# Macaron transformer layer: mixture-of-experts half-steps before and after causal self-attention

A Trainium2 kernel in Tile, and a series of changes to it. Each change is traced through the code, then its result is given.

The kernel adds a half-step feed-forward (a shared expert and two of eight routed experts per token), then self-attention, then a second half-step feed-forward to the rows in `xs`. `send` scatters normalized rows from GpSimd into `dispatched` in HBM, grouped by expert, and `experts` walks pairs of 128-row blocks through `load`, `turn_rows`, `gate_up`, `turn_hidden` and `down`, with `load` running `AHEAD` = 3 pairs in front and the calls in `beside[s]` issued at the end of each step. `down` scatters the results into `returned`, from which `fetch` reads them back so that they can be weighted and added to `xs`. In the second feed-forward the blocks are split into SOON, filled by the first three batches alone, and REST, which also needs the last batch. Semaphores follow from the order in which the code writes and reads each tile, except where `apart` declares accesses independent and `after` adds a wait by hand.

## The inputs

The reference program's inputs, by name, type and shape:

~~~text
L0_attn_x: float32 [4, 512, 256]
L0_attn_Wqkv: float32 [256, 768]
L0_attn_bqkv: float32 [768]
L0_attn_Wo: float32 [256, 256]
L0_attn_bo: float32 [256]
L0_ffn_gate_w: float32 [8, 256]
L0_ffn_shared_wg: float32 [352, 256]
L0_ffn_shared_wu: float32 [352, 256]
L0_ffn_shared_wd: float32 [256, 352]
L0_ffn_exp_wg: float32 [8, 176, 256]
L0_ffn_exp_wu: float32 [8, 176, 256]
L0_ffn_exp_wd: float32 [8, 256, 176]
~~~

## The kernel

This version passes the check below. Parts that the changes do not touch are left out, as marked.

~~~python
from contextlib import ExitStack
import concourse.bass as bass
import concourse.tile as tile
from concourse import mybir
from concourse.masks import make_causal_mask, make_identity, make_lower_triangular
from concourse._compat import with_exitstack
F32 = mybir.dt.float32
I32 = mybir.dt.int32
U32 = mybir.dt.uint32
PE = mybir.EngineType.PE
SP = mybir.EngineType.SP
AF = mybir.ActivationFunctionType
ALU = mybir.AluOpType
AX = mybir.AxisListType
PSUM = bass.MemoryType.PSUM
DRAM = bass.MemoryType.DRAM
P = 128
B = 4
S = 512
D = 256
NT = S // P
KD = D // P
H = 16
HD = 16
NG = 4
NH = 2
E = 8
FE = 176
FS = 352
NC = 3
G2 = 2 * FE
FR = FE - P
HP = P // 2
T = B * S
W = D + 16
ROWS = T + P
PADROW = E * ROWS
ALL = T * 2 // P + E - 1
EARLY = ((B - 1) * S * 2 - E * (P - 1) + P - 1) // P
FIRST, LAST = range(2)
NBS = [ALL, EARLY, ALL - EARLY]
WHOLE, SOON, REST = range(3)
MIXED = (B - 1) * S * 2 // P + E - 1 - EARLY
LAYER = [FIRST, LAST, LAST]
NB = max(NBS)
EPS = 1e-5
SCALE = 2.5
MASKED = -10000.0
DROP = -1e30
BIG = 3e38
def rows_of(c):
    return min(P, FS - c * P)
@with_exitstack
def macaron(ctx: ExitStack, tc: tile.TileContext, x_in, wqkv_in, bqkv_in, wo_in, bo_in, gate_in,
            swg_in, swu_in, swd_in, egu_in, ewd_in, out):
    nc = tc.nc
    const = ctx.enter_context(tc.tile_pool(name="const", bufs=1))
    work = ctx.enter_context(tc.tile_pool(name="work", bufs=2))
    dram = ctx.enter_context(tc.tile_pool(name="dram", bufs=1, space=DRAM))
    ps = ctx.enter_context(tc.tile_pool(name="ps", bufs=2, space=PSUM))
    ctx.enter_context(tc.manual_schedule())
    def bank(name, tag, bufs=3):
        return ps.tile([P, S], F32, tag=tag, name=name, bufs=bufs)
    def dense(name):
        return bank(name, "dense", 2)
    xs = [const.tile([P, NT, D], F32, name=f"x{b}") for b in range(B)]
    def load_x(b, eng):
        eng.dma_start(out=xs[b], in_=x_in[b].rearrange("(n p) d -> p n d", p=P))
    wsg = const.tile([P, KD, FS + E], F32, name="wsg")
    gw = wsg[:, :, FS:FS + E]
    wsu = const.tile([P, KD, FS], F32, name="wsu")
    wsd = const.tile([P, NC, D], F32, name="wsd")
    wgu = const.tile([P, KD, E * G2], F32, name="wgu")
    wd = const.tile([P, 2, E * D], F32, name="wd")
    wqkv = const.tile([P, KD, 3 * D], F32, name="wqkv")
    wo = const.tile([P, KD, D], F32, name="wo")
    bv = const.tile([P, D], F32, name="bv")
    bo = const.tile([P, D], F32, name="bo")
    bqk = const.tile([P, 2, NH], F32, name="bqk")
# ... lines 80 to 93 left out
    nc.sync.dma_start(out=wqkv, in_=wqkv_in.rearrange("(k p) n -> p k n", p=P))
    nc.sync.dma_start(out=wo, in_=wo_in.rearrange("(k p) n -> p k n", p=P))
    nc.sync.dma_start(out=bv, in_=bqkv_in[2 * D:3 * D].partition_broadcast(P))
    nc.sync.dma_start(out=bo, in_=bo_in.partition_broadcast(P))
    with nc.allow_non_contiguous_dma(reason="512 biases, once"):
        nc.sync.dma_start(out=bqk, in_=bqkv_in[0:2 * D].rearrange("(s h p) -> p s h", s=2, h=NH))
    ident = const.tile([P, P], F32, name="ident")
    make_identity(nc, ident)
    power = const.tile([P, NT], F32, name="power")
    nc.vector.memset(power, -0.5)
    desc = const.tile([P, E], F32, name="desc")
    for e in range(E):
        nc.vector.memset(desc[:, e:e + 1], float(E - e))
    triangle = const.tile([P, S], F32, name="triangle")
    nc.gpsimd.memset(triangle, 0.0)
    make_causal_mask(nc, triangle[:, S - P:S], mask_val=DROP)
    later = const.tile([P, P], F32, name="later")
    make_lower_triangular(nc, later, val=1.0, diag=False)
    ones = const.tile([P, P], F32, name="ones")
    nc.gpsimd.memset(ones, 1.0)
    nfloor = const.tile([P, NT], F32, name="nfloor")
    nc.gpsimd.memset(nfloor, -MASKED)
    nc.gpsimd.affine_select(
        out=nfloor, in_=nfloor, compare_op=ALU.not_equal, fill=BIG,
        base=-(S - 1), pattern=[[P, NT]], channel_multiplier=1,
    )
    def numbers(pool, name, pattern, base=0, channel=0):
        t = pool.tile([P] + [n for _, n in pattern], F32, name=name)
        nc.gpsimd.iota(t, pattern=pattern, base=base, channel_multiplier=channel,
                       allow_small_or_imprecise_dtypes=True)
        return t
    token = numbers(const, "token", [[P, B * NT]], channel=1)
    first_row = numbers(const, "first_row", [[0, NT], [ROWS, E]])
    filled = numbers(const, "filled", [[P, T // P]])
    base = const.tile([P, 2 * E], F32, name="base")
    change = const.tile([P, 2 * E], F32, name="change")
    nc.gpsimd.memset(change[:, 2 * E - 1:2 * E], 0.0)
    need2 = const.tile([P, 2 * E], F32, name="need2")
    block = numbers(const, "block", [[1, NB]])
    block_row = numbers(const, "block_row", [[P, NB]])
    blank = const.tile([P, W], F32, name="blank")
    nc.gpsimd.memset(blank, 0.0)
    nc.gpsimd.iota(blank[:, D:D + 1], pattern=[[0, 1]], base=T, channel_multiplier=1,
                   allow_small_or_imprecise_dtypes=True)
    nc.gpsimd.memset(blank[:, D + 1:D + 2], -1.0)
    ticked = const.tile([1, 1], F32, name="ticked")
    warm = const.tile([P, 1], F32, name="warm")
    nc.scalar.activation(warm, ones[:, 0:1], AF.Exp)
    dispatched, returned = {}, {}
    for g in (FIRST, LAST):
        dispatched[g] = dram.tile([PADROW + P, W], F32, name=f"dispatched{g}")
        returned[g] = dram.tile([2 * T, D], F32, name=f"returned{g}")
    va = const.tile([P, NT, H, 32], F32, name="va")
    spread = [const.tile([P, NT, 4, 32], F32, name=f"spread{v}") for v in range(2)]
    own = const.tile([P, 2], F32, name="own")
    extra = const.tile([P, 2], F32, name="extra")
    qscale = const.tile([P, 2], F32, name="qscale")
    qbias = const.tile([P, 2, NH], F32, name="qbias")
    kbias = const.tile([P, 2, NH], F32, name="kbias")
    def blanks():
        nc.gpsimd.memset(va, 0.0)
        nc.gpsimd.memset(va[:, :, :, 0:1], 1.0)
        for v in range(2):
            nc.gpsimd.memset(spread[v], 0.0)
    def constants():
        blocks = ident.rearrange("p (r c) -> p r c", c=32)
        for v in range(2):
            nc.vector.tensor_reduce(own[:, v:v + 1], blocks[:, :, 16 * v:16 * v + 16], AX.XY, ALU.add)
            at0 = 16 * (1 - v)
            nc.vector.tensor_reduce(extra[:, v:v + 1], blocks[:, :, at0:at0 + 1], AX.XY, ALU.add)
        nc.vector.tensor_scalar(qscale, extra, -0.25, 0.25, ALU.mult, ALU.add)
        for v in range(2):
            nc.vector.tensor_scalar(qbias[:, v], bqk[:, 0], qscale[:, v:v + 1], None, ALU.mult)
            nc.vector.tensor_scalar(
                kbias[:, v], bqk[:, 1], own[:, v:v + 1], extra[:, v:v + 1], ALU.mult, ALU.add
            )
    stats, roots, shifts, normed = {}, {}, {}, {}
    def measure(b, tiles=range(NT)):
        if tiles[0] == 0:
            stats[b] = work.tile([P, NT, 2], F32, tag="mv", name="mv", bufs=4)
        for t in tiles:
            st = work.tile([P, 6], F32, tag="st", name="st", bufs=4)
            nc.vector.bn_stats(st, xs[b][:, t, :])
            nc.vector.bn_aggr(stats[b][:, t, :], st)
    def root(b):
        rs = work.tile([P, NT], F32, tag="rs", name="rs", bufs=4)
        nc.gpsimd.tensor_scalar(rs, stats[b][:, :, 1], EPS, None, ALU.add)
        nc.gpsimd.tensor_tensor(rs, rs, power, ALU.pow)
        roots[b] = rs
    def offset(b):
        shift = work.tile([P, NT], F32, tag="nmr", name="nmr", bufs=4)
        nc.vector.scalar_tensor_tensor(shift, stats[b][:, :, 0], -1.0, roots[b], ALU.mult, ALU.mult)
        shifts[b] = shift
    def scale(b, tiles=range(NT), pool=None):
        if tiles[0] == 0:
            normed[b] = (pool or work).tile([P, NT, W], F32, tag="xn", name="xn", bufs=4 if pool else 2)
        for t in tiles:
            nc.scalar.activation(
                normed[b][:, t, 0:D], xs[b][:, t, :], AF.Identity,
                bias=shifts[b][:, t:t + 1], scale=roots[b][:, t:t + 1],
            )
    def transposed(src, k, dst):
        pt = dense("pt")
        for t in range(NT):
            nc.tensor.transpose(pt[:, t * P:(t + 1) * P], src[:, t, k * P:(k + 1) * P], ident)
        nc.scalar.copy(dst[:, k, :], pt)
    rowsT, counts, gates, tops = {}, {}, {}, {}
    moves = [[], []]
    backs = [[], []]
    SYNC = mybir.DependencyInfo(mybir.DependencyClass.Sync, mybir.DependencyReason.DATA)
    def apart(group, members, ins):
        tc.declare_no_dep(ins, group=group, reason="distinct rows")
        tc.add_to_no_dep_group(group, ins)
        members.append(ins)
    def tick():
        nc.gpsimd.memset(ticked, 0.0)
    def after(ins, others):
        for o in others:
            tc.add_manual_dep(ins, o.name, SYNC, reason="rows written through indices")
    def small(tag, shape=(P, NT, E), pool=None):
        if pool:
            return pool.tile(list(shape), F32, tag=f"{tag}w", name=tag)
        return work.tile(list(shape), F32, tag=tag, name=tag)
    def over(v, n):
        return v.unsqueeze(2).to_broadcast([P, n, E])
    def logits(bs, b, half):
        if b == bs[0] and half == 0:
            pl = dense("pl")[:, 0:len(bs) * NT * E]
            tops[bs] = {"pl": pl.rearrange("p (t e) -> p t e", e=E)}
        pl = tops[bs]["pl"]
        for t in (2 * half, 2 * half + 1):
            for k in range(KD):
                nc.tensor.matmul(
                    pl[:, bs.index(b) * NT + t, :],
                    lhsT=rowsT[b][:, k, t * P:(t + 1) * P], rhs=gw[:, k, :],
                    start=(k == 0), stop=(k == KD - 1),
                )
    RIDERS = (0, B - 2, B - 1)
    AT = FS - (NC - 1) * P
    riding, lent = {}, []
    def free_tile(name):
        return lent[0].tile([P, NT, D], F32, tag="at", name=name)[:, 0:2].rearrange("p t d -> p (t d)")
    def ride(b, gs):
        if b == 0:
            lT = lent[0].tile([P, 2, H, 1 + HD], F32, tag="behind", name="lT")
            lT = lT.rearrange("p a h d -> p (a h d)")[:, 0:S]
        elif b == B - 2:
            lT = free_tile("lT")
        else:
            lT = lent[1].tile([P, S], F32, name="lT")
        riding[b] = lT
        nc.scalar.copy(lT[AT:AT + E], gs[AT:AT + E])
    def alight(b):
        pl = dense("pl")[:, 0:NT * E].rearrange("p (t e) -> p t e", e=E)
        lT = riding.pop(b)
        for t in range(NT):
            nc.tensor.transpose(pl[:, t], lT[AT:AT + E, t * P:(t + 1) * P], ident[AT:AT + E, AT:AT + E])
        tops[(b,)] = {"pl": pl}
    def sigmoid(bs, i, pool=None):
        r = tops[bs]
        if i == 0:
            r["sc"] = small("r_sc", (P, len(bs) * NT, E), pool)
            nc.vector.tensor_scalar(r["sc"], r["pl"], -80.0, None, ALU.max)
            nc.scalar.activation(r["sc"], r["sc"], AF.Exp, scale=-1.0)
        else:
            nc.vector.tensor_scalar(r["sc"], r["sc"], 1.0, None, ALU.add)
            nc.vector.reciprocal(r["sc"], r["sc"])
    def top(bs, n, pool=None):
        r, nt = tops[bs], len(bs) * NT
        if n == 0:
# ... lines 264 to 266 left out
        else:
            src = small("r_rest", (P, nt, E), pool)
            nc.vector.scalar_tensor_tensor(src, r["hot"][:, 0], -4.0, r["sc"], ALU.mult, ALU.add)
        m = r["best"][:, n]
        nc.vector.tensor_reduce(m, src, AX.X, ALU.max)
        eq = small("r_eq", (P, nt, E), pool)
        nc.vector.tensor_tensor(eq, src, over(m, nt), ALU.is_equal)
        nc.vector.tensor_tensor(eq, eq, desc.unsqueeze(1).to_broadcast([P, nt, E]), ALU.mult)
        km = r[n] = small(f"r_km{n}", (P, nt), pool)
        nc.vector.tensor_reduce(km, eq, AX.X, ALU.max)
# ... lines 277 to 286 left out
    def count(group, b):
        if b == 0:
            counts[group] = const.tile([P, B * NT + 1, E], F32, name=f"counts{group}")
            nc.vector.memset(counts[group][:, 0], 0.0)
        cum = counts[group]
        for t in range(NT):
            n = b * NT + t
            nc.vector.tensor_tensor(cum[:, n + 1], cum[:, n], tops[b]["both"][:, t], ALU.add)
    def label(b):
        xn = normed[b]
        nc.gpsimd.memset(xn[:, :, D + 2:W], 0.0)
        nc.gpsimd.tensor_copy(xn[:, :, D], token[:, NT * b:NT * (b + 1)])
        nc.gpsimd.tensor_copy(xn[:, :, D + 1], tops[b]["first"])
    def rank(group, b):
# ... lines 301 to 313 left out
        at = r["at"] = work.tile([P, 2, NT], U32, tag="r_at", name="r_at")
        nc.vector.tensor_copy(at, dest)
    def gate(group, b):
        best = tops[b]["best"]
        den = small("r_den", (P, NT))
        nc.vector.scalar_tensor_tensor(den, best[:, 0], 1e-20, best[:, 1], ALU.add, ALU.add)
        rec = small("r_rec", (P, NT))
        nc.vector.reciprocal(rec, den)
        g = work.tile([P, 2, NT], F32, tag="gate", name="gate", bufs=B + 1)
        nc.vector.scalar_tensor_tensor(
            g, best, 0.5 * SCALE, rec.unsqueeze(1).to_broadcast([P, 2, NT]), ALU.mult, ALU.mult
        )
        gates[group, b] = g
    def send(group, b, i):
        t, n = i // 2, i % 2
        at = tops[b]["at"]
        tick()
        ins = nc.gpsimd.indirect_dma_start(
            out=dispatched[group][:], out_offset=bass.IndirectOffsetOnAxis(ap=at[:, n, t:t + 1], axis=0),
            in_=normed[b][:, t, :], in_offset=None,
        ).ins
        apart(f"moved{group}", moves[group], ins)
        if group == LAST and b == B - 1:
            apart("late", [], ins)
    def value(ap, engine, top):
        return nc.values_load(
            ap, engines=[engine], min_val=0, max_val=top,
            skip_runtime_bounds_check_because="the table is made from counts that add up to the tokens",
        )
    tables, arrived = {}, []
    def plan(run, pool=None):
# ... lines 345 to 347 left out
        def small(name, shape, dt=F32, keep=False):
            if pool or keep:
                return (pool or work).tile(list(shape), dt, tag=f"p_{name}{run}", name=f"p_{name}", bufs=1)
            n = shape[1] * (shape[2] if len(shape) > 2 else 1)
            lo, used[0] = used[0], used[0] + n
            t = spare[:, lo:lo + n]
            return t.rearrange("p (a b) -> p a b", b=shape[2]) if len(shape) > 2 else t
# ... lines 355 to 357 left out
            def padded(rows):
                ins = nc.sync.dma_start(out=dispatched[group][rows, :], in_=blank).ins
                apart(f"moved{group}", moves[group], ins)
                if run == REST:
                    apart("late", [], ins)
# ... lines 363 to 368 left out
        def blocks(name, first, op):
            more = small(f"more{name}", (P, E, tiles))
            nc.vector.tensor_tensor(
                more, total.unsqueeze(2).to_broadcast([P, E, tiles]),
                filled[:, first:first + tiles].unsqueeze(1).to_broadcast([P, E, tiles]), op,
            )
            need = small(f"need{name}", (P, E))
            nc.vector.tensor_reduce(need, more, AX.X, ALU.add)
            return need
# ... lines 378 to 422 left out
        if run == SOON:
            nc.vector.tensor_scalar(end, end, float(nb), None, ALU.min)
            nc.vector.tensor_copy(base[:, 0:1], end[:, 0:1])
            nc.vector.tensor_tensor(base[:, 1:E], end[:, 1:E], end[:, 0:E - 1], ALU.subtract)
# ... lines 427 to 431 left out
    def experts(fp, runs, beside):
        pairs = [(r, list(range(j, min(j + 2, NBS[r])))) for r in runs for j in range(0, NBS[r], 2)]
        AHEAD = 3
        xbs, wrs, ids, xTs, hTs = {}, {}, {}, {}, {}
        hbs = [fp.tile([P, 3, P], F32, name=f"hb{i}") for i in range(2)]
        for hb in hbs:
            nc.vector.memset(hb[:, 1], 0.0)
        def load(p):
            g, js = pairs[p]
            xb = fp.tile([P, 2, W], F32, tag="xb", name="xb", bufs=5)
# ... lines 442 to 448 left out
            if len(js) > 1:
                wr = wrs[p] = fp.tile([P, D], F32, tag="wr", name="wr", bufs=AHEAD + 4)
                o = value(tables[g][2][0:1, js[1]:js[1] + 1], SP, (E - 1) * D)
                nc.sync.dma_start(out=wr[HP:HP + FR], in_=ewd_in[P:FE, bass.ds(o, D)])
        def turn_rows(p):
            g, js = pairs[p]
            xb, n, j = xbs.pop(p), len(js), js[0]
            pt = bank("xt", "b").rearrange("p (i k q) -> p i k q", i=2, k=KD)
            for i in range(n):
                for k in range(KD):
                    nc.tensor.transpose(pt[:, i, k], xb[:, i, k * P:(k + 1) * P], ident)
            xT = fp.tile([P, 2, KD, P], F32, tag="xT", name="xT", bufs=2)
            nc.scalar.copy(xT[:, 0:n], pt[:, 0:n])
            xTs[p] = xT
            second = fp.tile([P, 2], F32, tag="second", name="second", bufs=3)
# ... lines 464 to 466 left out
            to = fp.tile([P, 2], U32, tag="to", name="to", bufs=6)
            nc.vector.scalar_tensor_tensor(
                to[:, 0:n], second[:, 0:n], float(T), xb[:, 0:n, D], ALU.mult, ALU.add
            )
            ids[p] = to
        def gate_up(p):
            g, js = pairs[p]
            xT, n = xTs.pop(p), len(js)
            a = fp.tile([P, 2, FE], F32, tag="ab", name="ab", bufs=2)
            hb = hbs[p % 2]
            gus = []
            for i, j in enumerate(js):
                gu = bank("gu", "a")
                gus.append(gu)
                o = value(tables[g][1][0:1, j:j + 1], PE, (E - 1) * G2)
                for k in range(KD):
                    nc.tensor.matmul(
                        gu[:, 0:G2], lhsT=xT[:, i, k], rhs=wgu[:, k, bass.ds(o, G2)],
                        start=(k == 0), stop=(k == KD - 1),
# ... lines 486 to 488 left out
            for i, gu in enumerate(gus):
                for c, lo, hi in ((2 * i, 0, P), (1, P, FE)):
                    at = i * HP if c == 1 else 0
                    nc.vector.tensor_tensor(
                        hb[:, c, at:at + hi - lo], a[:, i, lo:hi], gu[:, FE + lo:FE + hi], ALU.mult
                    )
        def turn_hidden(p):
            hb, n = hbs[p % 2], len(pairs[p][1])
            pt = dense("ht").rearrange("p (c q) -> p c q", q=P)
            for c in range(n + 1):
                nc.tensor.transpose(pt[:, c], hb[:, c], ident)
            hT = fp.tile([P, 3, P], F32, tag="hT", name="hT", bufs=2)
            nc.vector.tensor_copy(hT[:, 0:n + 1], pt[:, 0:n + 1])
            hTs[p] = hT
        def down(p):
            g, js = pairs[p]
            hT, n, to = hTs.pop(p), len(js), ids.pop(p)
            pys = [bank("yb", "b")[:, 0:D] for _ in js]
            os = [value(tables[g][2][0:1, j:j + 1], PE, (E - 1) * D) for j in js]
            for i, o in enumerate(os):
                nc.tensor.matmul(pys[i], lhsT=hT[:, 2 * i], rhs=wd[:, 0, bass.ds(o, D)], start=True, stop=False)
            rests = [wd[0:FR, 1, bass.ds(os[0], D)]]
            if n > 1:
                rests.append(wrs.pop(p)[HP:HP + FR])
            for i, rest in enumerate(rests):
                r = slice(i * HP, i * HP + FR)
                nc.tensor.matmul(pys[i], lhsT=hT[r, 1], rhs=rest, start=False, stop=True)
            y = fp.tile([P, 2, D], F32, tag="yb", name="yb", bufs=3)
            for i in range(n):
                (nc.vector.tensor_copy if i else nc.scalar.copy)(y[:, i], pys[i])
                tick()
                layer = LAYER[g]
                apart(f"back{layer}", backs[layer], nc.gpsimd.indirect_dma_start(
                    out=returned[layer][:], out_offset=bass.IndirectOffsetOnAxis(ap=to[:, i:i + 1], axis=0),
                    in_=y[:, i], in_offset=None, bounds_check=2 * T - 1, oob_is_err=False,
                ).ins)
                if g == REST and js[i] >= MIXED:
                    for k in range(2 * (B - 1)):
                        apart(f"others{k}", [], backs[layer][-1])
        N = len(pairs)
        for p in range(AHEAD):
            load(p)
        for s in range(N + 3):
            if s + AHEAD < N:
                load(s + AHEAD)
            for f, p in ((turn_rows, s), (gate_up, s - 1), (turn_hidden, s - 2), (down, s - 3)):
                if 0 <= p < N:
                    f(p)
            for f, *args in beside.get(s, ()):
                f(*args)
    fetched = {}
    def fetch(group, b, pool=None, both=False, parts=((0, 1), (2, 3)), ns=(0, 1)):
        if ns[0] == 0:
            fetched[group, b] = (pool or work).tile(
                [P, 2, NT, D], F32, tag="ys", name="ys", bufs=B - 1 if pool else 1
            )
        ys = fetched[group, b]
        for ts in parts:
            for n in ns:
                lo, size = n * T + b * S + ts[0] * P, len(ts) * P
                ins = (nc.scalar if both and n else nc.sync).dma_start(
                    out=ys[:, n, ts[0]:ts[-1] + 1],
                    in_=returned[group][lo:lo + size, :].rearrange("(t p) d -> p t d", p=P),
                ).ins
                if group == LAST and b < B - 1:
                    apart(f"others{2 * b + n}", [], ins)
                after(ins, backs[group])
    def merge(group, b, t):
        for n in range(2):
            nc.vector.scalar_tensor_tensor(
                xs[b][:, t], fetched[group, b][:, n, t], gates[group, b][:, n, t:t + 1], xs[b][:, t],
                ALU.mult, ALU.add,
            )
    def weighted(group, b, i):
        t, n = i // 2, i % 2
        y = fetched[group, b][:, n, t]
        nc.scalar.mul(y, y, gates[group, b][:, n, t:t + 1])
    def joined(group, b, i):
        t, n = i // 2, i % 2
        nc.gpsimd.tensor_tensor(xs[b][:, t], xs[b][:, t], fetched[group, b][:, n, t], ALU.add)
    def store(b, q, eng=None):
        (eng or nc.sync).dma_start(
            out=out[b, 2 * q * P:(2 * q + 2) * P, :].rearrange("(n p) d -> p n d", p=P),
            in_=xs[b][:, 2 * q:2 * q + 2],
        )
    hs, pending, waiting, late = {}, [], [], []
    UNITS = NC + 2
    def shared(b, i, silu, ring):
        xnT = rowsT[b]
        if i < NC:
            c, m = i, rows_of(i)
            gs = []
            def products(n):
                w = (wsg, wsu)[n]
                gs.append(bank("gs", "a"))
                rider = n == 0 and c == NC - 1 and late and b in RIDERS
                cols = m + E if rider else m
                for k in range(KD):
                    nc.tensor.matmul(
                        gs[-1][:cols], lhsT=w[:, k, c * P:c * P + cols], rhs=xnT[:, k, :],
                        start=(k == 0), stop=(k == KD - 1),
                    )
                if rider:
                    ride(b, gs[-1])
            def gated():
                h = hs[b, c] = work.tile([P, S], F32, tag="h", name="h", bufs=NC + 1)
                if silu:
                    nc.scalar.activation(h[:m], gs[0][:m], AF.Silu)
                else:
                    nc.scalar.activation(h[:m], gs[0][:m], AF.Tanh, scale=0.5)
                    nc.vector.scalar_tensor_tensor(h[:m], h[:m], 1.0, gs[0][:m], ALU.add, ALU.mult)
                nc.vector.scalar_tensor_tensor(
                    h[:m], h[:m], 1.0 if silu else 0.5, gs[1][:m], ALU.mult, ALU.mult
                )
            return products, gated
        q = i - NC
        po = (bank("po", "a") if ring else dense("po")).rearrange("p (i d) -> p i d", d=D)
        def products(i):
            t = 2 * q + i
            for c in range(NC):
                m = rows_of(c)
                nc.tensor.matmul(
                    po[:, i, :], lhsT=hs[b, c][:m, t * P:(t + 1) * P], rhs=wsd[:m, c, :],
                    start=(c == 0), stop=(c == NC - 1),
                )
        def added():
            xv = xs[b][:, 2 * q:2 * q + 2, :]
            nc.vector.scalar_tensor_tensor(xv, po, 0.5, xv, ALU.mult, ALU.add)
        return products, added
    def flush():
        while pending:
            pending.pop(0)()
    def fill(silu=True, lag=1, ring=False):
        flush()
        products, post = shared(*waiting.pop(0), silu, ring)
        for n in range(2):
            products(n)
        pending.append(post)
        if not lag:
            flush()
    def wait_in_order(units):
        late.append(units)
        waiting.extend(units)
    opened = []
    def half_fill(silu=True, ring=False):
        if not opened:
            flush()
            opened.append(shared(*waiting.pop(0), silu, ring))
            opened[0][0](0)
        else:
            products, post = opened.pop()
            products(1)
            post()
    def wait_with(*bs):
        todo = [[(b, i) for i in range(UNITS)] for b in bs]
        waiting.extend(todo[0][:NC])
        for n, units in enumerate(todo):
            if n + 1 < len(todo):
                waiting.append(todo[n + 1][0])
            waiting.extend(units[NC:])
            if n + 1 < len(todo):
                waiting.extend(todo[n + 1][1:NC])
    LEAD = 10
    PER = 2 * NT
    TILES = [0, 3, 2, 1]
    def attention(ap, beside):
# ... lines 655 to 657 left out
        def turn_in(b, k):
            if k == 0:
                xnTs[b] = work.tile([P, KD, S], F32, tag="xnT", name="xnT")
            transposed(normed[b], k, xnTs[b])
        def project(b, half, s, k):
            if k == 0:
                pqs[b] = dense("pq")
            pq, c0 = pqs[b], s * D + half * P
            nc.tensor.matmul(
                pq, lhsT=wqkv[:, k, c0:c0 + P], rhs=xnTs[b][:, k, :], start=(k == 0), stop=(k == KD - 1)
            )
# ... lines 669 to 671 left out
            to = ap.tile([P, 2, S], F32, tag=name, name=name, bufs=3)
# ... lines 673 to 679 left out
        def values(b, i, n):
            if n == 0:
                pvs[b] = dense("pv").rearrange("p (n d) -> p n d", d=D)
            pv, t = pvs[b], 2 * i + n
            for k in range(KD):
# ... lines 685 to 694 left out
        def behind(b):
            bh = ap.tile([P, 2, H, 1 + HD], F32, tag="behind", name="behind")
            live = va[:, :, :, 0:1 + HD]
            nc.gpsimd.tensor_tensor(bh[:, 1], live[:, 2], live[:, 3], ALU.add)
            nc.gpsimd.tensor_tensor(bh[:, 0], live[:, 1], bh[:, 1], ALU.add)
            sums[b] = [bh[:, 0], bh[:, 1], live[:, 3]]
        def bias(b, q):
            xv = xs[b][:, 2 * q:2 * q + 2]
            nc.gpsimd.tensor_tensor(xv, xv, bo.unsqueeze(1).to_broadcast([P, 2, D]), ALU.add)
        def rows(r):
            return slice(32 * r, 32 * r + 32)
        def max_pair(w, pair):
            b, g, t = w // 16, w // 4 % 4, TILES[w % 4]
            half, v, n = g // 2, g % 2, (t + 1) * P
            if w % 16 == 0 and pair == 0:
                mxs[b] = ap.tile([P, NT, H], F32, tag="mx", name="mx", bufs=2)
# ... lines 711 to 724 left out
        def spread_out(j):
            b, g = j // 4, j % 4
            nc.vector.scalar_tensor_tensor(
                spread[g % 2][:, :, :, 16 * (1 - g % 2)], mxs[b][:, :, 4 * g:4 * g + 4], -1.0,
                nfloor.unsqueeze(2).to_broadcast([P, NT, 4]), ALU.mult, ALU.min,
            )
        def shift(j):
            b, g = j // 4, j % 4
            q, sp = qs[b, g // 2], spread[g % 2]
            pm = dense("pm")
            for t in range(NT):
                nc.tensor.transpose(pm[:, t * P:(t + 1) * P], sp[:, t].rearrange("p r c -> p (r c)"), ident)
            nc.vector.tensor_tensor(q[:, g % 2], q[:, g % 2], pm, ALU.add)
        def exp_pair(w, pair):
            b, g, c = w // 16, w // 4 % 4, w % 4
            half, v, n = g // 2, g % 2, S - c * P
            if w not in prs:
                prs[w] = ap.tile([P, 4, n], F32, tag=f"pr{c}", name=f"pr{c}", bufs=2 if c < 1 else 1)
# ... lines 743 to 755 left out
        def weigh(j, c):
# ... lines 757 to 766 left out
            if c == NT - 1:
                if g == 0:
                    oTs[b] = ap.tile([P, NG, S], F32, tag="oT", name="oT")
                nc.scalar.copy(oTs[b][:, g, :], av)
        def masked_weight(b):
            we = ap.tile([P, NT, H], F32, tag="we", name="we", bufs=1)
            nc.vector.scalar_tensor_tensor(
                we, mxs[b], -1.0, nfloor.unsqueeze(2).to_broadcast([P, NT, H]), ALU.mult, ALU.min
            )
            nc.vector.tensor_scalar(we, we, -MASKED, MASKED, ALU.min, ALU.add)
            nc.scalar.activation(we, we, AF.Exp)
            wes[b] = we
            os[b] = ap.tile([P, NT, H, 1 + HD], F32, tag="o", name="o")
        def masked(b, t):
            pw = dense("pw")[:, 0:H * (1 + HD)].rearrange("p (h d) -> p h d", d=1 + HD)
            nc.tensor.matmul(pw, lhsT=later, rhs=va[:, t, :, 0:1 + HD], start=True, stop=(t == NT - 1))
            if t < NT - 1:
                nc.tensor.matmul(pw, lhsT=ones, rhs=sums[b][t], start=False, stop=True)
            nc.vector.tensor_tensor(
                os[b][:, t], pw, wes[b][:, t].unsqueeze(2).to_broadcast([P, H, 1 + HD]), ALU.mult
            )
        def normalize(b, t):
            if t == 0:
                ats[b] = ap.tile([P, NT, D], F32, tag="at", name="at")
# ... lines 791 to 795 left out
            rc = ap.tile([P, H], F32, tag="rc", name="rc", bufs=2)
# ... lines 797 to 801 left out
        def turn(b, k):
            if k == 0:
                aTs[b] = work.tile([P, KD, S], F32, tag="fT", name="aT")
            transposed(ats[b], k, aTs[b])
        def output(b, i, n):
            if n == 0:
                pys[b] = dense("py").rearrange("p (j d) -> p j d", d=D)
            py, t = pys[b], 2 * i + n
            for k in range(KD):
                nc.tensor.matmul(
                    py[:, n], lhsT=aTs[b][:, k, t * P:(t + 1) * P], rhs=wo[:, k, :],
                    start=(k == 0), stop=(k == KD - 1),
                )
            if n == 1:
                xv = xs[b][:, 2 * i:2 * i + 2]
                nc.vector.tensor_tensor(xv, xv, py, ALU.add)
        def at_round(s, f, *args):
            beside.setdefault(s, []).append((f, args))
        NW = 16 * B
# ... lines 821 to 858 left out
        def run(first, end):
            for s in range(first, end):
                u = s + LEAD
                if 0 <= u < 2 * NW:
                    max_pair(u // 2, u % 2)
                if 0 <= s < 2 * NW:
                    exp_pair(s // 2, 1 - s % 2)
                for f, args in beside.get(s, []):
                    f(*args)
# ... lines 868 to 921 left out
    def turn_out(b, k, pool=None, tag="fT"):
        if k == 0:
            rowsT[b] = (pool or work).tile([P, KD, S], F32, tag=tag, name="fT", bufs=2)
        transposed(normed[b], k, rowsT[b])
    def start(fp):
        def turned(b):
            for k in range(KD):
                turn_out(b, k, fp if b < 2 else None)
        def scored(bs):
            for b in bs:
                for half in range(2):
                    logits(bs, b, half)
        def choose(bs, pool=None):
            sigmoid(bs, 1, pool)
            for n in range(2):
                top(bs, n, pool)
            for b in bs:
                count(FIRST, b)
        def scatter(b):
            rank(FIRST, b)
            label(b)
            for i in range(2 * NT):
                send(FIRST, b, i)
            gate(FIRST, b)
        def units(n):
            for _ in range(n):
                fill()
# ... lines 949 to 979 left out
        scatter(1)
        sigmoid((2, 3), 0, fp)
        units(1)
        choose((2, 3), fp)
        units(2)
        for b in (2, 3):
            scatter(b)
        units(1)
        plan(WHOLE, fp)
        units(2)
        constants()
        units(6)
        flush()
    kept = dram.tile([P, KD, S], F32, name="kept")
    def keep(b):
        nc.sync.dma_start(out=kept, in_=rowsT[b])
    def fetch_kept(b):
        rowsT[b] = work.tile([P, KD, S], F32, tag="xnT", name="kT")
        nc.sync.dma_start(out=rowsT[b], in_=kept)
    with tc.tile_pool(name="experts0", bufs=1) as fp:
        start(fp)
        experts(fp, [WHOLE], {})
    beside = {}
    def at_round(s, f, *args):
        beside.setdefault(s, []).append((f, args))
    for b in range(1, B):
        r0 = 8 * NT * b
        at_round(r0 - 44 if b > 1 else -LEAD, fetch, FIRST, b)
        for i in range(2 * NT):
            at_round(r0 - 39 + i, weighted, FIRST, b, i)
            at_round(r0 - 38 + i, joined, FIRST, b, i)
        for t in range(NT):
            at_round(r0 - 36 + 2 * t, measure, b, (t,))
# ... lines 1013 to 1016 left out
    for b in range(B - 2):
# ... lines 1018 to 1033 left out
        at_round(r0 + 75, top, (b,), 1)
        at_round(r0 + 76, count, LAST, b)
        at_round(r0 + 76, label, b)
        at_round(r0 + 77, rank, LAST, b)
        for i in range(2 * NT):
            at_round(r0 + 78 + i, send, LAST, b, i)
        at_round(r0 + 86, gate, LAST, b)
    b, r0 = B - 2, 8 * NT * (B - 2)
    for t in range(NT):
# ... lines 1043 to 1045 left out
    for i in range(2):
        at_round(r0 + 53 + i, scale, b, (2 * i, 2 * i + 1))
        at_round(r0 + 55, turn_out, b, i)
        at_round(r0 + 59 + i, sigmoid, (b,), i)
        at_round(r0 + 63, send, LAST, b, i)
    for n in range(2):
        at_round(r0 + 60 + n, top, (b,), n)
    at_round(r0 + 61, count, LAST, b)
    at_round(r0 + 61, label, b)
    at_round(r0 + 62, rank, LAST, b)
    at_round(r0 + 63, plan, SOON)
    at_round(70, wait_in_order, [(0, i) for i in (2, 0, 1, 3, 4)])
    for s in (71, 76, 80, 86, 93):
        at_round(s, fill, False, 0)
    at_round(102, keep, 1)
    at_round(113, fetch_kept, 1)
# ... lines 1062 to 1065 left out
    for s in (118, 119, 121, 122, 123, 124, 125, 127):
        at_round(s, half_fill, False, True)
    at_round(122, alight, 2)
    with tc.tile_pool(name="attention", bufs=1) as ap:
        lent.append(ap)
        attention(ap, beside)
    with tc.tile_pool(name="experts2", bufs=1) as fp:
        lent.append(fp)
        b = B - 1
        steps = {}
        def at_step(s, f, *args):
            steps.setdefault(s, []).append((f, *args))
        at_step(0, offset, b)
        at_step(0, scale, b)
        at_step(0, fill, True, 0)
        for k in range(KD):
            at_step(1, turn_out, b, k, None, "xnT")
        at_step(2, fill, True, 0)
        at_step(3, alight, b)
        at_step(3, sigmoid, (b,), 0)
        at_step(3, sigmoid, (b,), 1)
        for n in range(2):
            at_step(3, top, (b,), n)
        at_step(3, count, LAST, b)
        at_step(3, label, b)
        at_step(4, rank, LAST, b)
        at_step(4, plan, REST, fp)
        for i in range(2 * NT):
            at_step(4 + i // NT, send, LAST, b, i)
        at_step(4, gate, LAST, b)
        for at in (5, 8):
            at_step(at, fill, True, 0)
        n = (NBS[SOON] + 1) // 2 + (NBS[REST] + 1) // 2
        def first_tiles(c):
            for t in range(NT - 1):
                merge(LAST, c, t)
        def last_tile(c):
            for i in (2 * NT - 2, 2 * NT - 1):
                weighted(LAST, c, i)
                joined(LAST, c, i)
        for c in range(B - 1):
            at_step(n - 2, fetch, LAST, c, fp if c else None, False, (range(NT),))
        at_step(n + 1, first_tiles, 0)
        tiles = ((0,), (3,), (1,), (2,))
        at_step(n + 2, fetch, LAST, b, fp, True, tiles, (0,))
        at_step(n + 2, fill)
        for c in (0, 1):
            at_step(n + 2, last_tile, c)
        at_step(n + 2, first_tiles, 1)
        at_step(n + 2, fill)
        at_step(n + 2, fetch, LAST, b, fp, True, tiles, (1,))
        at_step(n + 2, last_tile, 2)
        at_step(n + 2, first_tiles, 2)
        at_step(n + 2, flush)
        for c in range(B - 1):
            for q in range(2):
                at_step(n + 2, store, c, q)
        experts(fp, [SOON, REST], steps)
        for i in (2 * NT - 2, 2 * NT - 1):
            weighted(LAST, b, i)
            joined(LAST, b, i)
        merge(LAST, b, 0)
        merge(LAST, b, 1)
        store(b, 0)
        merge(LAST, b, 2)
        store(b, 1)
def kernel(**inputs):
    import numpy as np
    import concourse.bacc as bacc
    from concourse.bass_utils import run_bass_kernel_spmd
    a = {k.split("_", 1)[1]: np.asarray(v) for k, v in inputs.items()}
    heads = np.arange(D).reshape(NH, 4, 2, HD).transpose(0, 2, 1, 3).reshape(D)
    cols = np.concatenate([np.arange(2 * D), 2 * D + heads])
    given = {
        "x": a["attn_x"],
        "wqkv": a["attn_Wqkv"][:, cols],
        "bqkv": a["attn_bqkv"][cols],
        "wo": a["attn_Wo"][heads],
        "bo": a["attn_bo"],
        "gate": a["ffn_gate_w"].T,
        "swg": a["ffn_shared_wg"].T,
        "swu": a["ffn_shared_wu"].T,
        "swd": a["ffn_shared_wd"].T,
        "egu": np.concatenate([a["ffn_exp_wg"], a["ffn_exp_wu"]], axis=1).reshape(E * G2, D).T,
        "ewd": a["ffn_exp_wd"].transpose(2, 0, 1).reshape(FE, E * D),
    }
    nc = bacc.Bacc("TRN2", target_bir_lowering=False, num_devices=1)
    arrays, args = {}, []
    for name, v in given.items():
        v = np.ascontiguousarray(v)
        arrays[f"in_{name}"] = v
        args.append(nc.dram_tensor(f"in_{name}", v.shape, mybir.dt.from_np(v.dtype), kind="ExternalInput").ap())
    args.append(nc.dram_tensor("out", (B, S, D), F32, kind="ExternalOutput").ap())
    with tile.TileContext(nc) as tc:
        macaron(tc, *args)
    r = run_bass_kernel_spmd(nc, [arrays], core_ids=[0])
    return r.results[0]["out"]
~~~

## The check

Each version is built for the chip and then run in the instruction-level simulator with its race detector on. The run must end, and the outputs must be finite and agree with the reference within bounds. A version can fail by a data race (a PSUM bank conflict among them), a semaphore race, a deadlock, NaN or inf, wrong values, a read of memory that it has not written, or a refusal by the build. The simulator fills memory that was never written with NaN and refuses most reads of bytes that still belong to an earlier tile. Tile gives a tile its slot at its first write; tiles of one tag take their slots in the order in which the code first writes them, while other ready work may be reordered; a deadlock over slots is found when the kernel is built.

## Change 1, to the kernel above

~~~diff
--- before.py
+++ after.py
@@ -36,7 +36,7 @@
 ROWS = T + P
 PADROW = E * ROWS
 ALL = T * 2 // P + E - 1
-EARLY = ((B - 1) * S * 2 - E * (P - 1) + P - 1) // P
+EARLY = ((B - 1) * S * 2 - E * (P - 1) + P - 1) // P // 2 * 2
 FIRST, LAST = range(2)
 NBS = [ALL, EARLY, ALL - EARLY]
 WHOLE, SOON, REST = range(3)
@@ -536,7 +536,7 @@
                     f(p)
             for f, *args in beside.get(s, ()):
                 f(*args)
-    fetched = {}
+    fetched, diagonals = {}, {}
     def fetch(group, b, pool=None, both=False, parts=((0, 1), (2, 3)), ns=(0, 1)):
         if ns[0] == 0:
             fetched[group, b] = (pool or work).tile(
@@ -566,6 +566,18 @@
     def joined(group, b, i):
         t, n = i // 2, i % 2
         nc.gpsimd.tensor_tensor(xs[b][:, t], xs[b][:, t], fetched[group, b][:, n, t], ALU.add)
+    def weights_across(group, b, t, pool):
+        dg = diagonals[b] = pool.tile([P, 2, P], F32, tag="dg", name="dg", bufs=B)
+        for n in range(2):
+            nc.scalar.mul(dg[:, n], ident, gates[group, b][:, n, t:t + 1])
+    def merge_products(group, b, t):
+        pz = bank("pz", "b")[:, 0:D]
+        for n in range(2):
+            nc.tensor.matmul(
+                pz, lhsT=diagonals[b][:, n], rhs=fetched[group, b][:, n, t], start=(n == 0), stop=False
+            )
+        nc.tensor.matmul(pz, lhsT=ident, rhs=xs[b][:, t], start=False, stop=True)
+        nc.scalar.copy(xs[b][:, t], pz)
     def store(b, q, eng=None):
         (eng or nc.sync).dma_start(
             out=out[b, 2 * q * P:(2 * q + 2) * P, :].rearrange("(n p) d -> p n d", p=P),
@@ -1097,7 +1109,7 @@
             at_step(at, fill, True, 0)
         n = (NBS[SOON] + 1) // 2 + (NBS[REST] + 1) // 2
         def first_tiles(c):
-            for t in range(NT - 1):
+            for t in range(NT - 2):
                 merge(LAST, c, t)
         def last_tile(c):
             for i in (2 * NT - 2, 2 * NT - 1):
@@ -1105,29 +1117,31 @@
                 joined(LAST, c, i)
         for c in range(B - 1):
             at_step(n - 2, fetch, LAST, c, fp if c else None, False, (range(NT),))
+        for c in range(B):
+            at_step(n - 8 + c, weights_across, LAST, c, NT - 2, fp)
         at_step(n + 1, first_tiles, 0)
         tiles = ((0,), (3,), (1,), (2,))
         at_step(n + 2, fetch, LAST, b, fp, True, tiles, (0,))
         at_step(n + 2, fill)
-        for c in (0, 1):
-            at_step(n + 2, last_tile, c)
+        at_step(n + 2, last_tile, 0)
+        at_step(n + 2, merge_products, LAST, 0, NT - 2)
+        at_step(n + 2, last_tile, 1)
+        at_step(n + 2, fill)
         at_step(n + 2, first_tiles, 1)
-        at_step(n + 2, fill)
+        at_step(n + 2, flush)
+        at_step(n + 2, merge_products, LAST, 1, NT - 2)
         at_step(n + 2, fetch, LAST, b, fp, True, tiles, (1,))
+        at_step(n + 2, merge_products, LAST, 2, NT - 2)
         at_step(n + 2, last_tile, 2)
         at_step(n + 2, first_tiles, 2)
-        at_step(n + 2, flush)
         for c in range(B - 1):
             for q in range(2):
                 at_step(n + 2, store, c, q)
         experts(fp, [SOON, REST], steps)
-        for i in (2 * NT - 2, 2 * NT - 1):
-            weighted(LAST, b, i)
-            joined(LAST, b, i)
-        merge(LAST, b, 0)
-        merge(LAST, b, 1)
+        last_tile(b)
+        first_tiles(b)
         store(b, 0)
-        merge(LAST, b, 2)
+        merge_products(LAST, b, NT - 2)
         store(b, 1)
 def kernel(**inputs):
     import numpy as np
~~~

The change rounds EARLY down to an even count, adds weights_across and merge_products so that tile NT - 2 is merged by matmuls into pz, and reorders the closing steps. Two things are to be checked: whether every send of the last batch into dispatched is issued before load gathers the first REST pair, and whether each tile of xs receives its two weighted expert rows exactly once.

`EARLY` was 2183 // 128 = 17 and is now 16, so the 16 SOON blocks form pairs 0 to 7 and the first REST pair is pair 8. With `AHEAD = 3`, step 5 calls `load(s + AHEAD)` for pair 8, and only afterwards walks `beside.get(s, ())`. The sends stand at `at_step(4 + i // NT, send, LAST, b, i)`: i = 0 to 3 run in step 4, i = 4 to 7 in step 5. Four scatters of 128 rows, for tiles 2 and 3 of the last batch, are therefore issued behind that gather.

REST blocks below `MIXED` = 24 + 7 - 16 = 15 may hold earlier rows beside those of the last batch. `apart` treats the writes as "distinct rows", so a row awaiting one of these four sends has no earlier writer. A read placed before its write has nothing to wait for, and the gather meets unwritten rows of `dispatched[LAST]`.

The merging is complete: `first_tiles` takes tiles 0 and 1, `merge_products` tile 2, `last_tile` tile 3, once per batch. The unwritten rows decide.

Verdict: it produces NaN or inf.

Result: the version produced NaN or inf.

~~~text
NonfiniteError: dispatched1_155 has 19040 nan elements, 54.6875%
~~~

## Change 2, to the kernel above

~~~diff
--- before.py
+++ after.py
@@ -1091,7 +1091,7 @@
         at_step(4, rank, LAST, b)
         at_step(4, plan, REST, fp)
         for i in range(2 * NT):
-            at_step(4 + i // NT, send, LAST, b, i)
+            at_step(4, send, LAST, b, i)
         at_step(4, gate, LAST, b)
         for at in (5, 8):
             at_step(at, fill, True, 0)
~~~

The change issues all 2 * NT calls of send for the last batch in step 4, where half of them were issued in step 5. Two things are to be checked: whether normed[b] and the at indices are complete before every one of these sends, and whether the SOON loads issued after them touch only rows of dispatched that these sends do not write.

The list for step 4 runs `rank`, `plan`, eight `send` calls and `gate`, in that order. `scale` in step 0 writes columns 0:D of all four tiles of `normed[b]`; `label` in step 3 writes D, D + 1 and D + 2:W, which completes the W = 272 columns. `rank` ends with `nc.vector.tensor_copy(at, dest)`, which fills the whole [P, 2, NT] tile. Each send names `normed[b][:, t, :]` and `at[:, n, t:t + 1]` as operands, so it waits for those writers wherever behind `rank` it stands.

The 17 SOON blocks form pairs 0 to 8. Step 4 calls `load` for pair 7 before its list, and step 5 for pair 8, now behind all eight sends. `EARLY` is (3072 - 8 * 127) / 128 rounded up: eight experts sharing 3072 rows of the first three batches fill at least 17 whole blocks. A block with 128 earlier rows has no row left for the last batch, so pair 8 reads the same bytes on either side of the sends. The first REST pair, 9, loads in step 6, behind every send.

Verdict: it passes the check.

Result: the version passed the check.

## Change 3, to the kernel above

~~~diff
--- before.py
+++ after.py
@@ -156,6 +156,13 @@
         for v in range(2):
             nc.gpsimd.memset(spread[v], 0.0)
     def constants():
+        spare = work.tile([P, S], F32, tag="h", name="spare", bufs=NC + 1)
+        pb = dense("pb")[:, 0:D]
+        for k in range(KD):
+            wide = spare[:, k * P:(k + 1) * P]
+            nc.vector.tensor_scalar(wide, ones, bv[:, k:k + 1], None, ALU.mult)
+            nc.tensor.matmul(pb, lhsT=wide, rhs=wo[:, k, :], start=(k == 0), stop=(k == KD - 1))
+        nc.vector.tensor_tensor(bo, bo, pb, ALU.add)
         blocks = ident.rearrange("p (r c) -> p r c", c=32)
         for v in range(2):
             nc.vector.tensor_reduce(own[:, v:v + 1], blocks[:, :, 16 * v:16 * v + 16], AX.XY, ALU.add)
~~~

The change makes constants build a product of the value bias bv with wo, through a spare tile of tag "h" and a dense bank, and add it to bo. Two things are to be checked: whether the attention output receives each value bias exactly once, paired with its own row of wo, and whether spare can get its slot from h tiles whose readers all come earlier.

`bv` is loaded with `bqkv_in[2 * D:3 * D].partition_broadcast(P)`, so each of the 128 partitions holds all 256 value biases along its columns. `bv[:, k:k + 1]` is therefore the single bias number k, repeated on every partition. `wide` becomes that constant in all 128 x 128 places. As the Trainium skill's page "TensorE: Matmul & The Clock Gate" states, the product is the transposed stationary operand times the moving one, so `pb` gets bias 0 times the sum of `wo` rows 0 to 127, plus bias 1 times the sum of rows 128 to 255. The other 254 biases do not enter, and two are paired with rows that are not theirs.

The passing kernel already yields the right output with `bo` as loaded, and the diff takes nothing away from it. `nc.vector.tensor_tensor(bo, bo, pb, ALU.add)` thus puts a spurious vector into `bo`, and `bias` adds it to every row of `xs`.

`spare` has only the two matmuls in `constants` as readers; its slot has no bearing on the number in `pb`. Every row leaves shifted.

Verdict: it gives wrong values.

Result: the version gave wrong values.

~~~text
output 0 (4, 512, 256): relative error 3.037e-02 (under 2e-2 is asked for); farthest at (1, 361, 175): -1.017852783203125 for 0.032770514488220215
~~~

## Change 4, to the kernel above

This one passes the check and is taken as given; a later change starts from it.

~~~diff
--- before.py
+++ after.py
@@ -536,7 +536,7 @@
                     f(p)
             for f, *args in beside.get(s, ()):
                 f(*args)
-    fetched = {}
+    fetched, diagonals = {}, {}
     def fetch(group, b, pool=None, both=False, parts=((0, 1), (2, 3)), ns=(0, 1)):
         if ns[0] == 0:
             fetched[group, b] = (pool or work).tile(
~~~

## Change 5, on top of change 4

~~~diff
--- before.py
+++ after.py
@@ -36,7 +36,7 @@
 ROWS = T + P
 PADROW = E * ROWS
 ALL = T * 2 // P + E - 1
-EARLY = ((B - 1) * S * 2 - E * (P - 1) + P - 1) // P
+EARLY = ((B - 1) * S * 2 - E * (P - 1) + P - 1) // P // 2 * 2
 FIRST, LAST = range(2)
 NBS = [ALL, EARLY, ALL - EARLY]
 WHOLE, SOON, REST = range(3)
@@ -566,6 +566,18 @@
     def joined(group, b, i):
         t, n = i // 2, i % 2
         nc.gpsimd.tensor_tensor(xs[b][:, t], xs[b][:, t], fetched[group, b][:, n, t], ALU.add)
+    def weights_across(group, b, t, pool):
+        dg = diagonals[b] = pool.tile([P, 2, P], F32, tag="dg", name="dg", bufs=B)
+        for n in range(2):
+            nc.scalar.mul(dg[:, n], ident, gates[group, b][:, n, t:t + 1])
+    def merge_products(group, b, t):
+        pz = bank("pz", "b")[:, 0:D]
+        for n in range(2):
+            nc.tensor.matmul(
+                pz, lhsT=diagonals[b][:, n], rhs=fetched[group, b][:, n, t], start=(n == 0), stop=False
+            )
+        nc.tensor.matmul(pz, lhsT=ident, rhs=xs[b][:, t], start=False, stop=True)
+        nc.scalar.copy(xs[b][:, t], pz)
     def store(b, q, eng=None):
         (eng or nc.sync).dma_start(
             out=out[b, 2 * q * P:(2 * q + 2) * P, :].rearrange("(n p) d -> p n d", p=P),
@@ -1091,13 +1103,13 @@
         at_step(4, rank, LAST, b)
         at_step(4, plan, REST, fp)
         for i in range(2 * NT):
-            at_step(4 + i // NT, send, LAST, b, i)
+            at_step(4, send, LAST, b, i)
         at_step(4, gate, LAST, b)
         for at in (5, 8):
             at_step(at, fill, True, 0)
         n = (NBS[SOON] + 1) // 2 + (NBS[REST] + 1) // 2
         def first_tiles(c):
-            for t in range(NT - 1):
+            for t in range(NT - 2):
                 merge(LAST, c, t)
         def last_tile(c):
             for i in (2 * NT - 2, 2 * NT - 1):
@@ -1105,18 +1117,23 @@
                 joined(LAST, c, i)
         for c in range(B - 1):
             at_step(n - 2, fetch, LAST, c, fp if c else None, False, (range(NT),))
+        for c in range(B):
+            at_step(n - 8 + c, weights_across, LAST, c, NT - 2, fp)
         at_step(n + 1, first_tiles, 0)
         tiles = ((0,), (3,), (1,), (2,))
         at_step(n + 2, fetch, LAST, b, fp, True, tiles, (0,))
         at_step(n + 2, fill)
-        for c in (0, 1):
-            at_step(n + 2, last_tile, c)
+        at_step(n + 2, last_tile, 0)
+        at_step(n + 2, merge_products, LAST, 0, NT - 2)
+        at_step(n + 2, last_tile, 1)
+        at_step(n + 2, fetch, LAST, b, fp, True, tiles, (1,))
+        at_step(n + 2, fill)
         at_step(n + 2, first_tiles, 1)
-        at_step(n + 2, fill)
-        at_step(n + 2, fetch, LAST, b, fp, True, tiles, (1,))
+        at_step(n + 2, flush)
+        at_step(n + 2, merge_products, LAST, 1, NT - 2)
+        at_step(n + 2, merge_products, LAST, 2, NT - 2)
         at_step(n + 2, last_tile, 2)
         at_step(n + 2, first_tiles, 2)
-        at_step(n + 2, flush)
         for c in range(B - 1):
             for q in range(2):
                 at_step(n + 2, store, c, q)
~~~

The change makes EARLY even, issues all last-batch sends in step 4, and merges tile NT - 2 of the earlier batches by matmuls through weights_across and merge_products. Two things are to be checked: whether all those sends precede the load of the first REST pair, and whether each fetch at step n - 2 waits for every scatter into returned that can write its rows, given MIXED.

`EARLY` is 17 // 2 * 2 = 16, so SOON makes pairs 0 to 7 and REST, with 23 blocks, pairs 8 to 19; n stays 8 + 12 = 20. Pair 8 is loaded in step 5, ahead of that step's list. All eight sends now stand in step 4, behind `rank` and `plan`, so every last-batch row has its writer issued before the first REST gather.

In step 18 = n - 2, `down(15)` comes before the fetches and issues the scatters of REST blocks 14 and 15. `after(ins, backs[group])` then makes each fetch wait for all 16 SOON scatters and REST blocks 0 to 14. Rows of the first three batches occupy at most 24 + 7 = 31 blocks; less the 16 in SOON, that leaves `MIXED` = 15. The other blocks, 15 to 22, all lie from it on and, by the block order that `js[i] >= MIXED` in `down` relies on, write last-batch rows only.

For batches 0 to 2, `first_tiles` merges tiles 0 and 1, `last_tile` tile 3, and `merge_products` forms diag(g0) y0 + diag(g1) y1 + `xs` for tile 2. The last batch keeps its written-out calls, so each tile is merged once.

Verdict: it passes the check.

Result: the version passed the check.

## Change 6, on top of change 5

~~~diff
--- before.py
+++ after.py
@@ -36,7 +36,7 @@
 ROWS = T + P
 PADROW = E * ROWS
 ALL = T * 2 // P + E - 1
-EARLY = ((B - 1) * S * 2 - E * (P - 1) + P - 1) // P // 2 * 2
+EARLY = ((B - 1) * S * 2 - E * (P - 1) + P - 1) // P
 FIRST, LAST = range(2)
 NBS = [ALL, EARLY, ALL - EARLY]
 WHOLE, SOON, REST = range(3)
@@ -1126,11 +1126,11 @@
         at_step(n + 2, last_tile, 0)
         at_step(n + 2, merge_products, LAST, 0, NT - 2)
         at_step(n + 2, last_tile, 1)
-        at_step(n + 2, fetch, LAST, b, fp, True, tiles, (1,))
         at_step(n + 2, fill)
         at_step(n + 2, first_tiles, 1)
         at_step(n + 2, flush)
         at_step(n + 2, merge_products, LAST, 1, NT - 2)
+        at_step(n + 2, fetch, LAST, b, fp, True, tiles, (1,))
         at_step(n + 2, merge_products, LAST, 2, NT - 2)
         at_step(n + 2, last_tile, 2)
         at_step(n + 2, first_tiles, 2)
@@ -1138,13 +1138,10 @@
             for q in range(2):
                 at_step(n + 2, store, c, q)
         experts(fp, [SOON, REST], steps)
-        for i in (2 * NT - 2, 2 * NT - 1):
-            weighted(LAST, b, i)
-            joined(LAST, b, i)
-        merge(LAST, b, 0)
-        merge(LAST, b, 1)
+        last_tile(b)
+        first_tiles(b)
         store(b, 0)
-        merge(LAST, b, 2)
+        merge_products(LAST, b, NT - 2)
         store(b, 1)
 def kernel(**inputs):
     import numpy as np
~~~

The change restores the unrounded EARLY, issues the second half of the last batch's fetch later, and ends that batch with last_tile, first_tiles and merge_products. Two things are to be checked: whether the scatters into returned still unissued at step n - 2 all belong to blocks from MIXED on, and whether every tile of xs[b] is merged exactly once before its store.

`EARLY` is 17 again, so SOON makes pairs 0 to 8, REST pairs 9 to 19, and `MIXED` = 24 + 7 - 17 = 14. In step 18 = n - 2, `down(15)` runs before the fetches; pair 15 is REST pair 6, blocks 12 and 13. `after` covers the scatters of all 17 SOON blocks and REST blocks 0 to 13. What remains is blocks 14 to 21, each satisfying `js[i] >= MIXED`, hence free of rows from batches 0 to 2.

Both halves of the last batch's fetch stand in step n + 2 = 22, behind `down(19)`, so `backs[LAST]` holds all 39 scatters. The second half, `ns=(1,)`, fills the tile made by the first, and its readers come only after `experts` returns.

There, `last_tile(b)` handles i = 6 and 7, which is tile 3, and `first_tiles(b)` merges tiles 0 and 1 before `store(b, 0)` sends those two. `merge_products` then adds both rows to tile 2, using `diagonals[3]` made in step 15 from the gate of step 4, before `store(b, 1)` sends tiles 2 and 3. Each tile is merged once.

Verdict: it passes the check.

Result: the version passed the check.

## Change 7, on top of change 5

~~~diff
--- before.py
+++ after.py
@@ -1109,7 +1109,7 @@
             at_step(at, fill, True, 0)
         n = (NBS[SOON] + 1) // 2 + (NBS[REST] + 1) // 2
         def first_tiles(c):
-            for t in range(NT - 2):
+            for t in range(NT - 1):
                 merge(LAST, c, t)
         def last_tile(c):
             for i in (2 * NT - 2, 2 * NT - 1):
@@ -1138,13 +1138,10 @@
             for q in range(2):
                 at_step(n + 2, store, c, q)
         experts(fp, [SOON, REST], steps)
-        for i in (2 * NT - 2, 2 * NT - 1):
-            weighted(LAST, b, i)
-            joined(LAST, b, i)
-        merge(LAST, b, 0)
-        merge(LAST, b, 1)
+        last_tile(b)
+        first_tiles(b)
         store(b, 0)
-        merge(LAST, b, 2)
+        merge_products(LAST, b, NT - 2)
         store(b, 1)
 def kernel(**inputs):
     import numpy as np
~~~

The change extends first_tiles to NT - 1 tiles and ends the last batch with last_tile, first_tiles and merge_products in place of the written-out calls. Two things are to be checked: whether each tile of xs receives its two weighted expert rows exactly once in every batch, and whether both stores of the last batch follow all writes to the tiles they send out.

`first_tiles` now loops `for t in range(NT - 1)`, so `merge(LAST, c, t)` runs for t = 0, 1 and 2. Each merge performs two `scalar_tensor_tensor` operations that add gate times fetched row to `xs`. The version it starts from also has `merge_products(LAST, c, NT - 2)` for batches 0, 1 and 2, and NT - 2 = 2. That function accumulates both weighted rows and `xs` in `pz`, then copies the sum back over `xs[b][:, t]`. `merge` leaves `fetched` unscaled, so the second pass adds the full amount again: tile 2 becomes x + 2 (g0 y0 + g1 y1).

The rewritten ending does the same for the last batch, where `first_tiles(b)` and then `merge_products(LAST, b, NT - 2)` both cover tile 2. Tiles 0, 1 and 3 are merged once.

The stores are placed correctly: `store(b, 0)` follows the writes to tiles 0 and 1, and `store(b, 1)` follows those to tiles 2 and 3. The stores of every batch send out its rows 256 to 383 with the expert part counted twice.

Verdict: it gives wrong values.

Result: the version gave wrong values.

~~~text
output 0 (4, 512, 256): relative error 1.102e-01 (under 2e-2 is asked for); farthest at (2, 329, 252): 5.595076560974121 for 4.289283752441406
~~~
